# A change to a kernel

A Trainium2 kernel in raw Bass. Each change is traced through the code before it is run; then its result is given, and at the end why.

## The inputs

The reference program's inputs, by name, type and shape:

~~~text
x: float32 [4, 256, 256]
ctx_1024: float32 [4, 256, 128]
mask_BxS2_bf1: bool [4, 256]
L0_xattn_Wq: float32 [128, 128]
L0_xattn_bq: float32 [128]
L0_xattn_Wk: float32 [128, 128]
L0_xattn_bk: float32 [128]
L0_ffn_w_norm: float32 [256]
L0_ffn_w_gv: float32 [2048, 256]
L0_ffn_w_out: float32 [256, 1024]
L1_xattn_Wq: float32 [256, 2048]
L1_xattn_Wk: float32 [128, 1024]
L1_xattn_Wv: float32 [128, 1024]
L1_xattn_Wo: float32 [2048, 256]
L1_ffn_gate_w: float32 [256, 768]
L1_ffn_up_w: float32 [256, 768]
L1_ffn_down_w: float32 [768, 256]
L1_ffn_gate_scale: float32 [768]
L1_ffn_up_scale: float32 [768]
L1_ffn_down_scale: float32 [256]
~~~

## The kernel

This version passes the check below. Parts that the changes do not touch are left out, as marked.

~~~python
from contextlib import ExitStack
import concourse.bass as bass
from concourse import mybir
P = 128
F32 = mybir.dt.float32
F32R = mybir.dt.float32r
BF16 = mybir.dt.bfloat16
I32 = mybir.dt.int32
U8 = mybir.dt.uint8
ALU = mybir.AluOpType
ACT = mybir.ActivationFunctionType
AX = mybir.AxisListType
EPS = 1e-5
ROUND = 1.5 * 2.0**23
MASKED = 1e30
FP8_STEP = 1.5 * 2.0**20
FP8_LEAST = 2.0**-6
FP8_OVER = 3.4028e38 / 460.0
def xattn_ffn_kernel(nc, x, ctxT, mask, wq0T, bq, wk0T, bk, w_norm, wgvT, woutT, wq, wk, wv, wo,
                     w8, gate_scale, up_scale, down_scale, out):
    T, D = x.shape
    C = ctxT.shape[0]
    B, S = mask.shape
    NT = T // P
    TB = NT // B
    KD = D // P
    SC = S // P
    HID = woutT.shape[0]
    KH = HID // P
    HEADS = wq.shape[1] // P
    PAIRS = wk.shape[1] // P
    INNER = gate_scale.shape[1] * P
    KI = INNER // P
    TOK = TB * P
    HALF = T // 2
    TH = HALF // P
    RING = 2
    CHUNK = 1024
    EIGHTS = PAIRS // 2
    PIECE = w8.shape[1] // (B * EIGHTS)
    SCALE = float(P) ** -0.5
# ... lines 42 to 47 left out
    with ExitStack() as ctx:
        def sem(name):
            return ctx.enter_context(nc.semaphore(name))
        def tile(stack, name, shape, dt=F32):
            return stack.enter_context(nc.sbuf_tensor(name, shape, dt))
        xa = tile(ctx, "xa", [P, NT, D])
        xb = tile(ctx, "xb", [P, NT, D])
        ctx_hi = tile(ctx, "ctx_hi", [P, (B + 1) * S], F32R)
        ctx_lo = tile(ctx, "ctx_lo", [P, (B + 1) * S], F32R)
# ... lines 57 to 67 left out
        mask_all = tile(ctx, "mask_all", [P, B + 1, S + 1])
# ... lines 69 to 132 left out
        with ExitStack() as third:
# ... lines 134 to 136 left out
            v_lo = tile(third, "v_lo", [P, RING, SC, 2 * P], F32R)
            cs_hi = tile(third, "cs_hi", [P, S], F32R)
            cs_lo = tile(third, "cs_lo", [P, S], F32R)
            mask_now = tile(third, "mask_now", [P, S + 1])
            q_hi = tile(third, "q_hi", [P, 2 * TOK], F32R)
            q_lo = tile(third, "q_lo", [P, 2 * TOK], F32R)
# ... lines 143 to 150 left out
        xn4 = tile(ctx, "xn4", [P, TH, D])
        x4T_hi = tile(ctx, "x4T_hi", [P, KD, HALF], F32R)
        x4T_lo = tile(ctx, "x4T_lo", [P, KD, HALF], F32R)
        silu4 = tile(ctx, "silu4", [P, HALF])
        fuse = tile(ctx, "fuse", [P, HALF])
        f_hi = tile(ctx, "f_hi", [P, 2, HALF], F32R)
        f_lo = tile(ctx, "f_lo", [P, 2, HALF], F32R)
        pb = ctx.enter_context(nc.psum_tensor("pb", [P, 8, 512], F32))
        def bank(n):
            return pb[:, n, :]
        def bank16(n):
            return pb[:, n, :].bitcast(BF16)
        ld_w0, ld_wn, ld_mask, ld_scales = sem("ld_w0"), sem("ld_wn"), sem("ld_mask"), sem("ld_scales")
        ld_x = [sem(f"ld_x{b}") for b in range(B)]
        ld_wraw = [sem(f"ld_wraw{n}") for n in range(6)]
        ld_stage = [sem(f"ld_stage{n}") for n in range(2)]
        ld_eight = [sem(f"ld_eight{n}") for n in range(2)]
        stored = sem("stored")
        ident_zero, ident_done = sem("ident_zero"), sem("ident_done")
        filled = sem("filled")
        split_hi, split_lo = sem("split_hi"), sem("split_lo")
        w0hi_done, w0lo_done = sem("w0hi_done"), sem("w0lo_done")
        ld_ctx, ctx_hi_done, ctx_lo_done = [sem(f"ld_ctx{n}") for n in range(2)], sem("ctx_hi_done"), sem("ctx_lo_done")
        bn_done, mv_done = sem("bn_done"), sem("mv_done")
        ve1_done, ve2_done, ve3_done = sem("ve1_done"), sem("ve2_done"), sem("ve3_done")
        rstd1_done, rstd2_done, rstd3_done = sem("rstd1_done"), sem("rstd2_done"), sem("rstd3_done")
        qk_ps, qk_hi_done, qk_lo_done = sem("qk_ps"), sem("qk_hi_done"), sem("qk_lo_done")
        xn_done, xnT_ps, xnT_hi_done, xnT_lo_done = sem("xn_done"), sem("xnT_ps"), sem("xnT_hi_done"), sem("xnT_lo_done")
        e_ps, emax_done, exp1_done = sem("e_ps"), sem("emax_done"), sem("exp1_done")
        erec_done, norm1_done = sem("erec_done"), sem("norm1_done")
        aT_ps, aT_hi_done, aT_lo_done = sem("aT_ps"), sem("aT_hi_done"), sem("aT_lo_done")
        x1_ps, x1_done = sem("x1_ps"), sem("x1_done")
        wabs_done, wpart_done, wsum_ps, wmean_done = sem("wabs_done"), sem("wpart_done"), sem("wsum_ps"), sem("wmean_done")
        tern_sum, tern_clip, wgv8_done = sem("tern_sum"), sem("tern_clip"), sem("wgv8_done")
        wout8_done = sem("wout8_done")
        g_done, gmax_done, h_step, hr_done = sem("g_done"), sem("gmax_done"), sem("h_step"), sem("hr_done")
        hq_done, h0_done, base_done = sem("hq_done"), sem("h0_done"), sem("base_done")
        hqT_ps, hqT_done = sem("hqT_ps"), sem("hqT_done")
        gate_ps, value_ps, silu_done, u_done = sem("gate_ps"), sem("value_ps"), sem("silu_done"), sem("u_done")
        u_step, uqs_done, osc_done, ur_done, uq_done = sem("u_step"), sem("uqs_done"), sem("osc_done"), sem("ur_done"), sem("uq_done")
        uqT_ps, uqT_done, ffn_ps, x2_done = sem("uqT_ps"), sem("uqT_done"), sem("ffn_ps"), sem("x2_done")
        xn3_done, xT_ps, xT_hi_done, xT_lo_done = sem("xn3_done"), sem("xT_ps"), sem("xT_hi_done"), sem("xT_lo_done")
        mask_step = sem("mask_step")
        slot_done, maskslot_done = sem("slot_done"), sem("maskslot_done")
        q_ps, q_hi_done, q_lo_done = sem("q_ps"), sem("q_hi_done"), sem("q_lo_done")
        kv_ps, kv_hi_done, kv_lo_done = sem("kv_ps"), sem("kv_hi_done"), sem("kv_lo_done")
        s_ps, sm_done, exp_done, srec_done, norm_done, norm_v_done = (
            sem("s_ps"), sem("sm_done"), sem("exp_done"), sem("srec_done"), sem("norm_done"), sem("norm_v_done"))
        pT_ps, pT_hi_done, pT_lo_done = sem("pT_ps"), sem("pT_hi_done"), sem("pT_lo_done")
        oT_ps, oT_hi_done, oT_lo_done = sem("oT_ps"), sem("oT_hi_done"), sem("oT_lo_done")
        pool_passed, dve_passed = sem("pool_passed"), sem("dve_passed")
        attn_ps, x3_done = sem("attn_ps"), sem("x3_done")
        exp8_done, step8_done, sum8_done, near8_done, over8_done, w8_done = (
            sem("exp8_done"), sem("step8_done"), sem("sum8_done"), sem("near8_done"), sem("over8_done"), sem("w8_done"))
        xn4_done = sem("xn4_done")
        x4T_ps, x4T_hi_done, x4T_lo_done = sem("x4T_ps"), sem("x4T_hi_done"), sem("x4T_lo_done")
        g4_ps, u4_ps, silu4_done, fuse_done = sem("g4_ps"), sem("u4_ps"), sem("silu4_done"), sem("fuse_done")
        f_hi_done, f_lo_done, down_ps, dsc_done, y_done = sem("f_hi_done"), sem("f_lo_done"), sem("down_ps"), sem("dsc_done"), sem("y_done")
        WQ_PARTS = [(k, n) for n in range(HEADS * P // CHUNK) for k in range(KD)]
        SPLITS = [(wk, wk_hi[:], wk_lo[:]), (wv, wv_hi[:], wv_lo[:])]
        SPLITS += [(wq_v[:, k, n * CHUNK:(n + 1) * CHUNK], wq_hi[:, k, n * CHUNK:(n + 1) * CHUNK],
                    wq_lo[:, k, n * CHUNK:(n + 1) * CHUNK]) for k, n in WQ_PARTS]
        EARLY_SPLITS = len(SPLITS)
        HPC = CHUNK // D
        SPLITS += [(wo_v[:, h:h + HPC, :], wo_hi[:, h:h + HPC, :], wo_lo[:, h:h + HPC, :])
                   for h in range(0, HEADS, HPC)]
        NS = len(SPLITS)
        ABS_PARTS = 6
        ctx_raw = xb[:].rearrange("p t d -> p (t d)")[:, 0:B * S]
        CTX = B * S // 2
        def ctx_part(n):
            return slice(n * CTX, (n + 1) * CTX)
        def tiles(b):
            return slice(TB * b, TB * (b + 1))
        def kv_slot(i, k_tile, v_tile):
            if i % 2 == 0:
                return k_tile[:, (i // 2 + 1) % RING, :]
            return v_tile[:, ((i + 1) // 2) % RING, :, :].rearrange("p c n -> p (c n)")
        FREE8 = 2
        FREE = 1
        def staged(n):
            return stage[:, n % 2, :]
        def landed(eng, n):
            eng.wait_ge(ld_stage[n % 2], 16 * (n // 2 + 1))
        def as_f32(ap):
            return ap.bitcast(F32)
        block = ctx.enter_context(nc.Block())
        @block.sync
        def _(sp):
            for n in range(2):
                sp.dma_start(ctx_raw[:, ctx_part(n)], ctxT[:, ctx_part(n)]).then_inc(ld_ctx[n], 16)
            for b in range(B):
                sp.dma_start(xa[:, tiles(b), :], x_v[:, tiles(b), :]).then_inc(ld_x[b], 16)
            for n in range(4):
                sp.dma_start(wraw[:, n, :], wgv_v[:, n // 2, (n % 2) * CHUNK:(n % 2 + 1) * CHUNK]).then_inc(ld_wraw[n], 16)
            for n in range(2):
                sp.dma_start(wraw[:, 4 + n, :].rearrange("p (k n) -> p k n", n=D), wout_v[:, 4 * n:4 * n + 4, :]).then_inc(ld_wraw[4 + n], 16)
            sp.dma_start(wn[:], w_norm.rearrange("(a d) -> a d", a=1).broadcast_to([P, D])).then_inc(ld_wn, 16)
            sp.dma_start(dsc4[:], down_scale.rearrange("(a d) -> a d", a=1).broadcast_to([P, D])).then_inc(ld_scales, 16)
            for dst, src in ((gsc4, gate_scale), (usc4, up_scale)):
                sp.dma_start(dst[:], src).then_inc(ld_scales, 16)
            for n in range(NS):
                if n >= 2:
                    sp.wait_ge(split_hi, n - 1)
                    sp.wait_ge(split_lo, n - 1)
                dst = staged(n)
                if n >= EARLY_SPLITS:
                    dst = dst.rearrange("p (h d) -> p h d", d=D)
                sp.dma_start(dst, SPLITS[n][0]).then_inc(ld_stage[n % 2], 16)
            sp.wait_ge(split_hi, NS)
            sp.wait_ge(split_lo, NS)
            with sp.Fori(0, B) as b:
                for q in range(EIGHTS):
                    sp.wait_ge(sum8_done, b * EIGHTS + q + 1)
                    sp.dma_start(stage[:, q % 2, 0:PIECE], w8[:, bass.ds((b * EIGHTS + q) * PIECE, PIECE)]).then_inc(ld_eight[q % 2], 16)
            with sp.Fori(0, 2) as h:
                sp.wait_ge(y_done, (h + 1) * 2 + FREE)
                sp.dma_start(out_v[:, bass.ts(h, TH), :], xb[:, bass.ts(h, TH), :]).then_inc(stored, 16)
            sp.wait_ge(stored, 32)
        @block.gpsimd
        def _(pool):
            g = nc.gpsimd
            g.dma_start(mask_all[:, 0:B, 0:S], mask.rearrange("(a b) s -> a b s", a=1).broadcast_to([P, B, S])).then_inc(ld_mask, 16)
            g.memset(identf[:], 0.0).then_inc(ident_zero, 1)
            g.memset(nhalf[:], -0.5).then_inc(filled, 1)
            pool.wait_ge(ident_zero, 1)
            g.affine_select(out=identf[:], in_=identf[:], compare_op=ALU.not_equal, fill=1.0, base=0,
                            pattern=[[-1, P]], channel_multiplier=1).then_inc(ident_done, 1)
            pool.wait_ge(ident_done, 1)
            g.tensor_copy(identb[:], identf[:]).then_inc(ident_done, 1)
            def split(n):
                pool.wait_ge(split_hi, n + 1)
                raw, lo, hi = staged(n), SPLITS[n][2], SPLITS[n][1]
                if n >= EARLY_SPLITS:
                    raw = raw.rearrange("p (h d) -> p h d", d=D)
                g.tensor_tensor(lo, raw, as_f32(hi), ALU.subtract).then_inc(split_lo, 1)
            def power(planes, b, ve_done, rstd_done):
                pool.wait_ge(ve_done, b + 1)
                g.tensor_tensor(rstd[:, planes, tiles(b)], ve[:, planes, tiles(b)], nhalf[:, planes, tiles(b)], ALU.pow).then_inc(rstd_done, 1)
                pool.wait_ge(rstd_done, b + 1)
            def rows(dst, src, b, done):
                for t in range(TB):
                    tt = TB * b + t
                    g.tensor_scalar(dst[:, t, :], src[:, tt, :], nmean[:, tt:tt + 1], rstd[:, 0, tt:tt + 1],
                                    ALU.add, ALU.mult).then_inc(done, 1)
            def rows1(b):
                power(slice(0, 1), b, ve1_done, rstd1_done)
                if b >= 2:
                    pool.wait_ge(xnT_ps, b - 1)
                rows(xn1[:, b % 2, :, :], xa, b, xn_done)
            def probs1(b):
                pool.wait_ge(erec_done, b + 1)
                for t in range(SC):
                    g.tensor_scalar(pr[:, b % 2, t, :], pr[:, b % 2, t, :], erec[:, b, t:t + 1], 1.0,
                                    ALU.mult, ALU.mult).then_inc(norm1_done, 1)
            def base(b):
                power(slice(0, 2), b, ve2_done, rstd2_done)
                rows(xb[:, tiles(b), :], xa, b, h0_done)
                pool.wait_ge(h0_done, TB * (b + 1))
                g.tensor_tensor(xb[:, tiles(b), :], xb[:, tiles(b), :], xa[:, tiles(b), :], ALU.add).then_inc(base_done, 1)
            def quantised(b):
                pool.wait_ge(hr_done, b + 1)
                g.tensor_scalar(hq[:, b, :, :], gbuf[:, b % 2, :, :], -ROUND, 1.0, ALU.add, ALU.mult).then_inc(hq_done, 1)
            def ternary_out(n):
                pool.wait_ge(tern_clip, 4 + n + 1)
                g.tensor_scalar(wout8[:, 4 * n:4 * n + 4, :].rearrange("p k n -> p (k n)"), wraw[:, 4 + n, :], -ROUND, 1.0,
                                ALU.add, ALU.mult).then_inc(wout8_done, 1)
            pool.wait_ge(filled, 4)
            rows1(0)
            rows1(1)
# ... lines 321 to 329 left out
            quantised(1)
            split(0)
            ternary_out(0)
            ternary_out(1)
            def integers(j):
                if j >= 2:
                    pool.wait_ge(uqT_ps, j - 1)
                pool.wait_ge(ur_done, j + 1)
                g.tensor_scalar(uq[:, j % 2, :], ur[:], -ROUND, 1.0, ALU.add, ALU.mult).then_inc(uq_done, 1)
            def rows3(b):
                power(slice(0, 1), b, ve3_done, rstd3_done)
                if b >= 1:
                    pool.wait_ge(xT_ps, b)
                rows(xn3, xb, b, xn3_done)
            for j in range(NT):
                if j in (1, 2):
                    base(j + 1)
                integers(j)
                if j >= 4 and j % TB == 0:
                    rows3(j // TB - 2)
                if j in (1, 2):
                    quantised(j + 1)
                split(j + 1)
            rows3(B - 2)
            split(NS - 1)
            rows3(B - 1)
            def slots(b, b4):
                g.tensor_copy(cs_hi[:], as_f32(ctx_hi[:, bass.ts(b, S)])).then_inc(slot_done, 1)
                g.tensor_copy(cs_lo[:], as_f32(ctx_lo[:, bass.ts(b, S)])).then_inc(slot_done, 1)
            pool.wait_ge(xT_lo_done, B)
            slots(0, 0)
            pool.wait_ge(mask_step, 4)
            g.tensor_copy(mask_now[:], mask_all[:, 0, :]).then_inc(maskslot_done, 1)
            def normalise(count):
                pool.wait_ge(srec_done, count)
                pool.sem_inc(pool_passed, 1)
                for k in range(2):
                    g.tensor_scalar(sm[:, k, :], sm[:, k, :], srec[:, k:k + 1], mask_now[:, S:S + 1],
                                    ALU.mult, ALU.mult).then_inc(norm_done, 1)
            normalise(1)
            with pool.Fori(0, B) as b:
                for i in range(PAIRS):
                    if i == PAIRS - 2:
                        pool.wait_ge(kv_ps, b * PAIRS + PAIRS)
                        slots(b + 1, 0)
                    if i == PAIRS - 1:
                        pool.wait_ge(sm_done, b * (4 * PAIRS) + 4 * PAIRS)
                        pool.wait_ge(norm_done, b * (2 * PAIRS) + 2 * PAIRS)
                        pool.wait_ge(norm_v_done, b * (2 * PAIRS) + 2 * PAIRS)
                        g.tensor_copy(mask_now[:], mask_all[:, b + 1, :]).then_inc(maskslot_done, 1)
                    normalise(b * (2 * PAIRS) + 2 * (i + 1) + 1)
                    n = b * EIGHTS + i // 2
                    if i % 2 == 0:
                        pool.wait_ge(step8_done, n + 1)
                        g.tensor_tensor(sum8, stage[:, i // 2 % 2, 0:PIECE], step8, ALU.add).then_inc(sum8_done, 1)
                        pool.wait_ge(sum8_done, n + 1 + FREE8)
                        g.tensor_tensor(sum8, sum8, step8, ALU.subtract).then_inc(near8_done, 1)
                    else:
                        pool.wait_ge(over8_done, n + 1)
                        g.tensor_tensor(w8r[:, bass.ds(n * PIECE, PIECE)], sum8, step8, ALU.add).then_inc(w8_done, 1)
            pool.wait_ge(ve3_done, B + 1)
            g.tensor_tensor(rstd[:, 0, :], ve[:, 0, :], nhalf[:, 0, :], ALU.pow).then_inc(rstd3_done, 1)
        @block.scalar
        def _(act):
            a = nc.scalar
            def split(n):
                landed(act, n)
                raw = staged(n)
                if n >= EARLY_SPLITS:
                    raw = raw.rearrange("p (h d) -> p h d", d=D)
                a.activation(SPLITS[n][1], raw, ACT.Copy).then_inc(split_hi, 1)
            for n, w in enumerate((wq0T, wk0T)):
                act.dma_start(w0[:, n, :], w).then_inc(ld_w0, 16)
# ... lines 403 to 406 left out
            for n in range(2):
                act.wait_ge(ld_ctx[n], 16)
                a.activation(ctx_hi[:, ctx_part(n)], ctx_raw[:, ctx_part(n)], ACT.Copy).then_inc(ctx_hi_done, 1)
            def sums(n):
                act.wait_ge(ld_wraw[n], 16)
                if n >= 1:
                    act.wait_ge(wabs_done, n)
                a.activation(ur[:], wraw[:, n, :], ACT.Abs, accum_out=wabs[:, n:n + 1]).then_inc(wabs_done, 1)
            def projected1(b):
                act.wait_ge(qk_ps, b + 1)
                if b >= 2:
                    act.wait_ge(e_ps, b - 1)
                for n in range(2):
                    a.activation(qk_hi[:, b % 2, n * S:(n + 1) * S], bank(4 * (b % 2))[:, n * S:(n + 1) * S], ACT.Identity,
                                 bias=bqk[:, n:n + 1]).then_inc(qk_hi_done, 1)
            def rows1(b):
                act.wait_ge(xnT_ps, b + 1)
                if b >= 2:
                    act.wait_ge(x1_ps, b - 1)
                a.activation(xnT_hi[:, b % 2, :, :].rearrange("p k t -> p (k t)"), bank(4 * (b % 2) + 1), ACT.Copy).then_inc(xnT_hi_done, 1)
            def exps1(b):
                act.wait_ge(emax_done, b + 1)
                if b >= 2:
                    act.wait_ge(aT_ps, b - 1)
                for t in range(SC):
                    a.activation(pr[:, b % 2, t, :], bank(4 * (b % 2) + 2)[:, t * S:(t + 1) * S], ACT.Exp,
                                 bias=emax[:, b, t:t + 1], accum_out=esum[:, b, t:t + 1]).then_inc(exp1_done, 1)
            def probs1(b):
                act.wait_ge(aT_ps, b + 1)
                if b >= 1:
                    act.wait_ge(x1_ps, b)
                a.activation(aT_hi[:].rearrange("p k t -> p (k t)"), bank(4 * (b % 2) + 3), ACT.Copy).then_inc(aT_hi_done, 1)
# ... lines 439 to 458 left out
            def ternary(n):
                act.wait_ge(tern_clip, n + 1)
                a.activation(wgv8[:, n // 2, n % 2 * CHUNK:(n % 2 + 1) * CHUNK], wraw[:, n, :], ACT.Identity,
                             bias=minus_round[:]).then_inc(wgv8_done, 1)
# ... lines 463 to 492 left out
            def keys_or_values(count, i):
                act.wait_ge(kv_ps, count)
                a.activation(kv_slot(i, k_hi, v_hi), bank(7), ACT.Copy).then_inc(kv_hi_done, 1)
            def queries(count):
                act.wait_ge(q_ps, count)
                a.activation(q_hi[:], bank(0), ACT.Copy, scale=-SCALE).then_inc(q_hi_done, 1)
            def exps(done):
                for k in range(4):
                    act.wait_ge(sm_done, done + k + 1)
                    a.activation(sm[:, k, :], sm[:, k, :], ACT.Exp, bias=smin[:, k:k + 1], scale=-1.0,
                                 accum_out=ssum[:, k:k + 1]).then_inc(exp_done, 1)
# ... lines 504 to 532 left out
        def _(dve):
# ... lines 534 to 541 left out
            for t in (ctx_hi[:, B * S:], ctx_lo[:, B * S:]):
                v.memset(as_f32(t), 0.0).then_inc(filled, 1)
            for t in (xT_hi[:, :, B * TOK:], xT_lo[:, :, B * TOK:]):
                v.memset(as_f32(t), 0.0).then_inc(filled, 1)
            dve.wait_ge(w0hi_done, 1)
            v.tensor_tensor(w0_lo[:], w0[:], as_f32(w0_hi[:]), ALU.subtract).then_inc(w0lo_done, 1)
            for n in range(2):
                dve.wait_ge(ctx_hi_done, n + 1)
                v.tensor_tensor(ctx_lo[:, ctx_part(n)], ctx_raw[:, ctx_part(n)], as_f32(ctx_hi[:, ctx_part(n)]), ALU.subtract).then_inc(ctx_lo_done, 1)
            bn_count = [0]
            def stats(src, sl):
                for t in range(sl.start, sl.stop):
                    v.bn_stats(bnst[:, t, :], src[:, t, :]).then_inc(bn_done, 1)
                bn_count[0] += sl.stop - sl.start
                dve.wait_ge(bn_done, bn_count[0])
                for t in range(sl.start, sl.stop):
                    v.bn_aggr(mv[:, t, :], bnst[:, t, :]).then_inc(mv_done, 1)
                dve.wait_ge(mv_done, bn_count[0])
                v.tensor_scalar(nmean[:, sl], mv[:, sl, 0], -1.0, None, ALU.mult)
            def stats1(b):
                dve.wait_ge(ld_x[b], 16)
                stats(xa, tiles(b))
                v.tensor_scalar(ve[:, 0, tiles(b)], mv[:, tiles(b), 1], EPS, None, ALU.add).then_inc(ve1_done, 1)
            def qk_low(b):
                dve.wait_ge(qk_hi_done, 2 * (b + 1))
                for n in range(2):
                    cols = slice(n * S, (n + 1) * S)
                    v.scalar_tensor_tensor(qk_lo[:, b % 2, cols], bank(4 * (b % 2))[:, cols], bqk[:, n:n + 1],
                                           as_f32(qk_hi[:, b % 2, cols]), ALU.add, ALU.subtract).then_inc(qk_lo_done, 1)
            def rows1_low(b):
                dve.wait_ge(xnT_hi_done, b + 1)
                v.tensor_tensor(xnT_lo[:, b % 2, :, :].rearrange("p k t -> p (k t)"), bank(4 * (b % 2) + 1),
                                as_f32(xnT_hi[:, b % 2, :, :]).rearrange("p k t -> p (k t)"), ALU.subtract).then_inc(xnT_lo_done, 1)
            def maxima1(b):
                dve.wait_ge(e_ps, b + 1)
                v.tensor_reduce(emax[:, b, :], bank(4 * (b % 2) + 2).rearrange("p (t s) -> p t s", s=S), AX.X, ALU.max,
                                negate=True).then_inc(emax_done, 1)
            def inverse1(b):
                dve.wait_ge(exp1_done, SC * (b + 1))
                v.reciprocal(erec[:, b, :], esum[:, b, :]).then_inc(erec_done, 1)
            def probs1_low(b):
                dve.wait_ge(aT_hi_done, b + 1)
                if b >= 1:
                    dve.wait_ge(x1_ps, b)
                v.tensor_tensor(aT_lo[:].rearrange("p k t -> p (k t)"), bank(4 * (b % 2) + 3),
                                as_f32(aT_hi[:]).rearrange("p k t -> p (k t)"), ALU.subtract).then_inc(aT_lo_done, 1)
            def added1(b):
                dve.wait_ge(x1_ps, b + 1)
                sl = tiles(b)
                v.tensor_tensor(xa[:, sl, :].rearrange("p t d -> p (t d)"), bank(4 * (b % 2) + 3), xa[:, sl, :].rearrange("p t d -> p (t d)"),
                                ALU.add).then_inc(x1_done, 1)
            def weight_means():
                dve.wait_ge(wsum_ps, 1)
                for n, count in enumerate((D * 2 * HID, HID * D)):
                    v.tensor_scalar(wmean[:, n:n + 1], bank(5)[:, n:n + 1], 1.0 / count, EPS, ALU.mult, ALU.max).then_inc(wmean_done, 1)
                dve.wait_ge(wmean_done, 2)
                v.reciprocal(wscale[:], wmean[:]).then_inc(wmean_done, 1)
                dve.wait_ge(wmean_done, 3)
            def ternary(n):
                w = wraw[:, n, :]
                which = n // 4
                v.tensor_scalar(w, w, wscale[:, which:which + 1], ROUND, ALU.mult, ALU.add).then_inc(tern_sum, 1)
                dve.wait_ge(tern_sum, n + 1)
                v.tensor_scalar(w, w, ROUND + 1.0, ROUND - 1.0, ALU.min, ALU.max).then_inc(tern_clip, 1)
            def centred(b):
                sl = tiles(b)
                dve.wait_ge(x1_done, b + 1)
                stats(xa, sl)
                v.tensor_scalar(ve[:, 0, sl], mv[:, sl, 1], EPS, None, ALU.add)
                v.tensor_scalar(ve[:, 1, sl], mv[:, sl, 1], 1.0 + EPS, EPS * EPS, ALU.mult, ALU.add).then_inc(ve2_done, 1)
                if b == 0:
                    dve.wait_ge(ld_wn, 16)
                if b >= 2:
                    dve.wait_ge(hq_done, b - 1)
                for t in range(TB):
                    tt = TB * b + t
                    v.scalar_tensor_tensor(gbuf[:, b % 2, t, :], xa[:, tt, :], mv[:, tt, 0:1], wn[:], ALU.subtract, ALU.mult).then_inc(g_done, 1)
                dve.wait_ge(g_done, TB * (b + 1))
                v.tensor_reduce(hmax[:, sl], gbuf[:, b % 2, :, :], AX.X, ALU.max, apply_absolute_value=True).then_inc(gmax_done, 1)
            h_count = [0]
            def h_next(ins):
                h_count[0] += 1
                ins.then_inc(h_step, 1)
                dve.wait_ge(h_step, h_count[0])
            def scaled(b):
                sl = tiles(b)
                dve.wait_ge(gmax_done, b + 1)
                dve.wait_ge(rstd2_done, b + 1)
                h_next(v.tensor_tensor(hmax[:, sl], hmax[:, sl], rstd[:, 1, sl], ALU.mult))
                h_next(v.tensor_scalar(hstep[:, sl], hmax[:, sl], EPS, 1.0 / 127.0, ALU.max, ALU.mult))
                h_next(v.reciprocal(hrec[:, sl], hstep[:, sl]))
                h_next(v.tensor_tensor(hqs[:, sl], hrec[:, sl], rstd[:, 1, sl], ALU.mult))
                for t in range(TB):
                    tt = TB * b + t
                    ins = v.tensor_scalar(gbuf[:, b % 2, t, :], gbuf[:, b % 2, t, :], hqs[:, tt:tt + 1], ROUND, ALU.mult, ALU.add)
                ins.then_inc(hr_done, 1)
            def transposed(b):
                v.tensor_scalar(gsc[:, tiles(b)], hstep[:, tiles(b)], wmean[:, 0:1], None, ALU.mult)
                dve.wait_ge(hqT_ps, b + 1)
                if b >= 2:
                    dve.wait_ge(value_ps, TB * (b - 1))
                v.tensor_copy(hqT[:, b % 2, :, :].rearrange("p k t -> p (k t)"), bank16(1 if b == 0 else 7)[:, 0:KD * TOK]).then_inc(hqT_done, 1)
            u_count = [0]
            def u_next(ins):
                u_count[0] += 1
                ins.then_inc(u_step, 1)
                dve.wait_ge(u_step, u_count[0])
            def hidden(j):
                dve.wait_ge(silu_done, j + 1)
                dve.wait_ge(value_ps, j + 1)
                if j >= 2:
                    dve.wait_ge(ur_done, j - 1)
                v.tensor_tensor(u[j % 2], pb[:, 0:2, :].rearrange("p k n -> p (k n)"), sg[:], ALU.mult).then_inc(u_done, 1)
                dve.wait_ge(u_done, j + 1)
                one = slice(j, j + 1)
                u_next(v.tensor_reduce(umax[:, one], u[j % 2], AX.X, ALU.max, apply_absolute_value=True))
                u_next(v.tensor_scalar(ucl[:, one], umax[:, one], gsc[:, one], EPS, ALU.mult, ALU.max))
                u_next(v.reciprocal(urec[:, one], ucl[:, one]))
                v.tensor_scalar(uqs[:, one], urec[:, one], gsc[:, one], 127.0, ALU.mult, ALU.mult).then_inc(uqs_done, 1)
                v.tensor_scalar(osc[:, one], ucl[:, one], 1.0 / 127.0, wmean[:, 1:2], ALU.mult, ALU.mult).then_inc(osc_done, 1)
            def second(j):
                dve.wait_ge(ffn_ps, j + 1)
                dve.wait_ge(osc_done, j + 1)
                dve.wait_ge(base_done, j // TB + 1)
                v.scalar_tensor_tensor(xb[:, j, :], bank(6)[:, 0:D], osc[:, j:j + 1], xb[:, j, :], ALU.mult, ALU.add).then_inc(x2_done, 1)
            def third_stats(b):
                dve.wait_ge(x2_done, TB * (b + 1))
                stats(xb, tiles(b))
                v.tensor_scalar(ve[:, 0, tiles(b)], mv[:, tiles(b), 1], EPS, None, ALU.add).then_inc(ve3_done, 1)
            def third_low(b):
                dve.wait_ge(xT_hi_done, b + 1)
                cols = slice(b * TOK, (b + 1) * TOK)
                v.tensor_tensor(xT_lo[:, :, cols], bank(4).rearrange("p (k t) -> p k t", k=KD), as_f32(xT_hi[:, :, cols]),
                                ALU.subtract).then_inc(xT_lo_done, 1)
            stats1(0)
            stats1(1)
            qk_low(0)
            qk_low(1)
            maxima1(0)
            maxima1(1)
            rows1_low(0)
            inverse1(0)
            rows1_low(1)
            inverse1(1)
            stats1(2)
            probs1_low(0)
            qk_low(2)
            added1(0)
            probs1_low(1)
            stats1(3)
            maxima1(2)
            added1(1)
            inverse1(2)
            rows1_low(2)
            qk_low(3)
            probs1_low(2)
            centred(0)
            maxima1(3)
            dve.wait_ge(wabs_done, ABS_PARTS)
            v.tensor_reduce(wpart[:, 0:1], wabs[:, 0:4], AX.X, ALU.add).then_inc(wpart_done, 1)
            v.tensor_reduce(wpart[:, 1:2], wabs[:, 4:6], AX.X, ALU.add).then_inc(wpart_done, 1)
            added1(2)
            scaled(0)
# ... lines 705 to 711 left out
            ternary(3)
            probs1_low(3)
            centred(1)
            added1(3)
            scaled(1)
            hidden(0)
            ternary(4)
            ternary(5)
            for j in range(1, NT + 2):
                if j < NT:
                    hidden(j)
                if j >= 2:
                    second(j - 2)
                if j % TB == 1 and j + 1 < NT:
                    transposed(j // TB + 1)
                if 2 <= j <= 3:
                    scaled(j)
                if j <= 2:
                    centred(j + 1)
                if j >= 3 and j % TB == 1:
                    third_stats((j - 3) // TB)
                if j >= 5 and j % TB == 1:
                    third_low((j - 5) // TB)
            third_low(B - 1)
            dve.wait_ge(ld_mask, 16)
            v.tensor_reduce(mask_all[:, 0:B, S], mask_all[:, 0:B, 0:S], AX.X, ALU.max).then_inc(mask_step, 1)
            dve.wait_ge(mask_step, 1)
            v.tensor_scalar(mask_all[:, 0:B, 0:S], mask_all[:, 0:B, 0:S], -MASKED, MASKED, ALU.mult, ALU.add).then_inc(mask_step, 1)
            v.memset(mask_all[:, B, :], 0.0).then_inc(mask_step, 2)
            def q_low(count):
                dve.wait_ge(q_hi_done, count)
                v.scalar_tensor_tensor(q_lo[:], bank(0), -SCALE, as_f32(q_hi[:]), ALU.mult, ALU.subtract).then_inc(q_lo_done, 1)
            def kv_low(count, i):
                dve.wait_ge(kv_hi_done, count)
                v.tensor_tensor(kv_slot(i, k_lo, v_lo), bank(7), as_f32(kv_slot(i, k_hi, v_hi)), ALU.subtract).then_inc(kv_lo_done, 1)
            def masked(heads_done, mask_count):
                for k in range(4):
                    if k == 0:
                        dve.wait_ge(maskslot_done, mask_count)
                    if k % 2 == 0:
                        dve.wait_ge(s_ps, heads_done + k // 2 + 1)
                        dve.sem_inc(dve_passed, 1)
                    v.tensor_tensor_reduce(out=sm[:, k, :], in0=bank(1 + k // 2)[:, (k % 2) * S:(k % 2 + 1) * S],
                                           in1=mask_now[:, 0:S], scale=1.0, scalar=3.0e38, op0=ALU.add, op1=ALU.min,
                                           accum_out=smin[:, k:k + 1]).then_inc(sm_done, 1)
            def normalise(exps_before, sums_inverted):
                for h in range(2):
                    two = slice(2 * h, 2 * h + 2)
                    dve.wait_ge(exp_done, exps_before + 2 * (h + 1))
                    v.reciprocal(srec[:, two], ssum[:, two]).then_inc(srec_done, 1)
                dve.wait_ge(srec_done, sums_inverted)
                for k in (2, 3):
                    v.tensor_scalar(sm[:, k, :], sm[:, k, :], srec[:, k:k + 1], mask_now[:, S:S + 1],
                                    ALU.mult, ALU.mult).then_inc(norm_v_done, 1)
            kv_low(1, -2)
            q_low(1)
# ... lines 768 to 770 left out
            with dve.Fori(0, B) as b:
                for i in range(PAIRS):
                    q_low(b * PAIRS + i + 2)
                    for c in range(SC):
                        dve.wait_ge(pT_hi_done, b * (SC * PAIRS) + SC * i + c + 1)
                        v.tensor_tensor(pT_lo[:, c, :], bank(3 + c), as_f32(pT_hi[:, c, :]), ALU.subtract).then_inc(pT_lo_done, 1)
                    kv_low(b * PAIRS + i + 3, i)
                    masked(b * (2 * PAIRS) + 2 * (i + 1), b + (2 if i == PAIRS - 1 else 1))
                    normalise(b * (4 * PAIRS) + 4 * (i + 1), b * (2 * PAIRS) + 2 * (i + 2))
                    dve.wait_ge(oT_hi_done, b * PAIRS + i + 1)
                    v.tensor_tensor(oT_lo[:, i % 2, :], bank(5), as_f32(oT_hi[:, i % 2, :]), ALU.subtract).then_inc(oT_lo_done, 1)
                    n = b * EIGHTS + i // 2
                    if i % 2 == 0:
# ... lines 784 to 787 left out
                        dve.wait_ge(exp8_done, n + 1)
                        v.tensor_scalar(step8, step8, FP8_LEAST, FP8_STEP, ALU.max, ALU.mult).then_inc(step8_done, 1)
                    else:
                        dve.wait_ge(near8_done, n + 1)
                        v.tensor_scalar(step8, sum8, FP8_OVER, 0.0, ALU.mult, ALU.mult).then_inc(over8_done, 1)
                dve.wait_ge(attn_ps, b + 1)
                rows = xb[:, bass.ts(b, TB), :]
                v.tensor_tensor(rows, bank(6).rearrange("p (t d) -> p t d", d=D), rows, ALU.add).then_inc(x3_done, 1)
            dve.wait_ge(x3_done, B + FREE)
            stats(xb, slice(0, NT))
            v.tensor_scalar(ve[:, 0, :], mv[:, :, 1], EPS, None, ALU.add).then_inc(ve3_done, 1)
            dve.wait_ge(rstd3_done, B + 1)
            dve.wait_ge(ld_scales, 48)
            with dve.Fori(0, 2) as h:
                dve.wait_ge(y_done, h * 2 + FREE)
                for t in range(TH):
                    v.tensor_scalar(xn4[:, t, :], xb[:, h * TH + t, :], mv[:, h * TH + t, 0:1], rstd[:, 0, bass.ds(h * TH + t, 1)],
                                    ALU.subtract, ALU.mult).then_inc(xn4_done, 1)
                for k in range(KD):
                    dve.wait_ge(x4T_hi_done, h * KD + k + 1)
                    v.tensor_tensor(x4T_lo[:, k, :], bank(k), as_f32(x4T_hi[:, k, :]), ALU.subtract).then_inc(x4T_lo_done, 1)
                for i in range(KI):
                    dve.wait_ge(silu4_done, h * KI + i + 1)
                    dve.wait_ge(u4_ps, h * KI + i + 1)
                    if i >= 1:
                        dve.wait_ge(f_hi_done, h * KI + i)
                        dve.wait_ge(f_lo_done, h * KI + i)
                    v.scalar_tensor_tensor(fuse[:], bank(4 + i % 2), usc4[:, i:i + 1], silu4[:], ALU.mult, ALU.mult).then_inc(fuse_done, 1)
                    dve.wait_ge(f_hi_done, h * KI + i + 1)
                    v.tensor_tensor(f_lo[:, i % 2, :], fuse[:], as_f32(f_hi[:, i % 2, :]), ALU.subtract).then_inc(f_lo_done, 1)
                dve.wait_ge(down_ps, h + 1)
                for n in range(2):
                    y = pb[:, 6 + n, :].rearrange("p (t d) -> p t d", d=D)
                    v.tensor_tensor(xn4[:, 2 * n:2 * n + 2, :], y, dsc4[:].rearrange("p (a d) -> p a d", a=1).broadcast_to([P, 2, D]), ALU.mult).then_inc(dsc_done, 1)
                dve.wait_ge(dsc_done, h * 2 + 2 + FREE)
                for n in range(2):
                    rows = xb[:, bass.ds(h * TH + 2 * n, 2), :]
                    v.tensor_tensor(rows, xn4[:, 2 * n:2 * n + 2, :], rows, ALU.add).then_inc(y_done, 1)
        @block.tensor
        def _(pe):
            t_ = nc.tensor
            def product(dst, terms, start=True, stop=True, check=False):
                last = None
                n = len(terms) * 3
                k = 0
                for lh, ll, rh, rl in terms:
                    for a_, b_ in ((lh, rh), (lh, rl), (ll, rh)):
                        last = t_.matmul(dst, a_, b_, start=start and k == 0, stop=stop and k == n - 1,
                                         skip_group_check=check)
                        k += 1
                return last
            def project1(b):
                cols = slice(b * S, (b + 1) * S)
                if b >= 2:
                    pe.wait_ge(qk_lo_done, 2 * (b - 1))
                    pe.wait_ge(ctx_lo_done, 2)
                for n in range(2):
                    last = product(bank(4 * (b % 2))[:, n * S:(n + 1) * S],
                                   [(w0_hi[:, n, :], w0_lo[:, n, :], ctx_hi[:, cols], ctx_lo[:, cols])])
                last.then_inc(qk_ps, 1)
            def rows1(b):
                pe.wait_ge(xn_done, TB * (b + 1))
                if b >= 2:
                    pe.wait_ge(xnT_lo_done, b - 1)
                for k in range(KD):
                    for t in range(TB):
                        last = t_.transpose(bank(4 * (b % 2) + 1)[:, k * TOK + t * P:k * TOK + (t + 1) * P],
                                            xn1[:, b % 2, t, k * P:(k + 1) * P], identf[:])
                last.then_inc(xnT_ps, 1)
            def energy(b):
                pe.wait_ge(qk_lo_done, 2 * (b + 1))
                if b >= 2:
                    pe.wait_ge(exp1_done, SC * (b - 1))
                z = b % 2
                for t in range(SC):
                    q = slice(t * P, (t + 1) * P)
                    last = product(bank(4 * z + 2)[:, t * S:(t + 1) * S],
                                   [(qk_hi[:, z, q], qk_lo[:, z, q], qk_hi[:, z, S:], qk_lo[:, z, S:])])
                last.then_inc(e_ps, 1)
            def probs(b):
                pe.wait_ge(norm1_done, SC * (b + 1))
                if b >= 2:
                    pe.wait_ge(x1_done, b - 1)
                for k in range(SC):
                    for t in range(SC):
                        last = t_.transpose(bank(4 * (b % 2) + 3)[:, k * S + t * P:k * S + (t + 1) * P],
                                            pr[:, b % 2, t, k * P:(k + 1) * P], identf[:])
                last.then_inc(aT_ps, 1)
            def mix(b):
                pe.wait_ge(aT_lo_done, b + 1)
                pe.wait_ge(xnT_lo_done, b + 1)
                z = b % 2
                for t in range(TB):
                    rows = slice(t * P, (t + 1) * P)
                    last = product(bank(4 * z + 3)[:, t * D:(t + 1) * D],
                                   [(xnT_hi[:, z, k, rows], xnT_lo[:, z, k, rows], aT_hi[:, k, :], aT_lo[:, k, :])
                                    for k in range(KD)])
                last.then_inc(x1_ps, 1)
# ... lines 886 to 913 left out
            def hidden(j):
                pe.wait_ge(uq_done, j + 1)
                if j >= 1:
                    pe.wait_ge(uqT_done, j)
                for k in range(KH):
                    last = t_.transpose(bank16(5)[:, k * P:(k + 1) * P], uq[:, j % 2, k * P:(k + 1) * P], identb[:])
                last.then_inc(uqT_ps, 1)
            def ffn_out(j):
                pe.wait_ge(uqT_done, j + 1)
                if j == 0:
                    pe.wait_ge(wout8_done, 2)
                if j >= 1:
                    pe.wait_ge(x2_done, j)
                for k in range(KH):
                    last = t_.matmul(bank(6)[:, 0:D], uqT[:, k, :], wout8[:, k, :], start=k == 0, stop=k == KH - 1)
                last.then_inc(ffn_ps, 1)
            def rows3(b):
                pe.wait_ge(xn3_done, TB * (b + 1))
                if b >= 1:
                    pe.wait_ge(xT_lo_done, b)
                for k in range(KD):
                    for t in range(TB):
                        last = t_.transpose(bank(4)[:, k * TOK + t * P:k * TOK + (t + 1) * P],
                                            xn3[:, t, k * P:(k + 1) * P], identf[:])
                last.then_inc(xT_ps, 1)
# ... lines 939 to 970 left out
            for j in range(2, NT + 2):
# ... lines 972 to 974 left out
                ffn_out(j - 2)
                if j % TB == 0 and j + TB < NT:
                    integers(j // TB + 1)
                if j >= 5 and j % TB == 1:
                    rows3((j - 5) // TB)
            rows3(B - 1)
            def keys_values(i, free, slots):
                pe.wait_ge(slot_done, slots)
                if free is not None:
                    pe.wait_ge(kv_lo_done, free)
                    pe.wait_ge(kv_hi_done, free)
                if i % 2 == 0:
                    for n in range(2):
                        pair = (i + 2 + n) % PAIRS
                        cols = slice(pair * P, (pair + 1) * P)
                        last = product(bank(7)[:, n * S:(n + 1) * S], [(wk_hi[:, cols], wk_lo[:, cols], cs_hi[:], cs_lo[:])])
                else:
                    pair = (i + 1) % PAIRS
                    cols = slice(pair * P, (pair + 2) * P)
                    for c in range(SC):
                        rows = slice(c * P, (c + 1) * P)
                        last = product(bank(7)[:, c * 2 * P:(c + 1) * 2 * P],
                                       [(cs_hi[:, rows], cs_lo[:, rows], wv_hi[:, cols], wv_lo[:, cols])])
                last.then_inc(kv_ps, 1)
            def queries(i, b, free):
                if free is not None:
                    pe.wait_ge(q_lo_done, free)
                    pe.wait_ge(q_hi_done, free)
                tok = bass.ts(b, TOK)
                for h in range(2):
                    cols = slice((2 * i + h) * P, (2 * i + h + 1) * P)
                    last = product(bank(0)[:, h * TOK:(h + 1) * TOK],
                                   [(wq_hi[:, k, cols], wq_lo[:, k, cols], xT_hi[:, k, tok], xT_lo[:, k, tok]) for k in range(KD)])
                last.then_inc(q_ps, 1)
            def scores(i, q_count, free):
                slot, keys = (i // 2) % RING, slice(i % 2 * S, (i % 2 + 1) * S)
                pe.wait_ge(q_lo_done, q_count)
                pe.wait_ge(q_hi_done, q_count)
                if free is not None:
                    pe.wait_ge(sm_done, free)
                for h in range(2):
                    for t in range(TB):
                        rows = slice(h * TOK + t * P, h * TOK + (t + 1) * P)
                        last = product(bank(1 + h)[:, t * S:(t + 1) * S],
                                       [(q_hi[:, rows], q_lo[:, rows], k_hi[:, slot, keys], k_lo[:, slot, keys])])
                    last.then_inc(s_ps, 1)
            def attn_out(i, count):
                pe.wait_ge(oT_hi_done, count)
                pe.wait_ge(oT_lo_done, count + FREE)
                for h in range(2):
                    for t in range(TB):
                        rows = slice(h * TOK + t * P, h * TOK + (t + 1) * P)
                        head = 2 * i + h
                        last = product(bank(6)[:, t * D:(t + 1) * D],
                                       [(oT_hi[:, i % 2, rows], oT_lo[:, i % 2, rows], wo_hi[:, head, :], wo_lo[:, head, :])],
                                       start=head == 0 and t == 0, stop=head == HEADS - 1, check=True)
                return last
            pe.wait_ge(split_lo, NS)
            pe.wait_ge(filled, 8)
            keys_values(-2, None, 2)
            pe.wait_ge(x2_done, NT)
            queries(0, 0, None)
            keys_values(-1, 1, 2)
            scores(0, 1, None)
            with pe.Fori(0, B) as b:
                for i in range(PAIRS):
                    g0 = b * PAIRS + i
                    queries((i + 1) % PAIRS, b + (i + 1) // PAIRS, g0 + 1)
                    for c in range(SC):
                        if c == 0:
                            pe.wait_ge(norm_done, b * (2 * PAIRS) + 2 * (i + 1))
                            pe.wait_ge(norm_v_done, b * (2 * PAIRS) + 2 * (i + 1))
                            pe.wait_ge(pT_lo_done, b * (SC * PAIRS) + SC * i + FREE)
                        for k in range(4):
                            last = t_.transpose(bank(3 + c)[:, k * P:(k + 1) * P], sm[:, k, c * P:(c + 1) * P], identf[:])
                        last.then_inc(pT_ps, 1)
                    keys_values(i, g0 + 2, b * 2 + (4 if i + 2 >= PAIRS else 2))
                    scores((i + 1) % PAIRS, g0 + 2, b * (4 * PAIRS) + 4 * (i + 1))
                    for c in range(SC):
# ... lines 1054 to 1070 left out
            with pe.Fori(0, 2) as h:
# ... lines 1072 to 1078 left out
                for i in range(KI + 1):
# ... lines 1080 to 1090 left out
                    if i >= 1:
# ... lines 1092 to 1094 left out
                        for t in range(TH):
                            for part in (f_hi, f_lo):
                                last = t_.matmul(bank(6 + t // 2)[:, (t % 2) * D:(t % 2 + 1) * D], part[:, (i - 1) % 2, t * P:(t + 1) * P],
                                                 down8[:, i - 1, :], start=i == 1 and t % 2 == 0 and part is f_hi,
                                                 stop=i == KI and part is f_lo, skip_group_check=True)
                last.then_inc(down_ps, 1)
_ORDER = ["x", "ctxT", "mask", "wq0T", "bq", "wk0T", "bk", "w_norm", "wgvT", "woutT", "wq", "wk", "wv", "wo",
          "w8", "gate_scale", "up_scale", "down_scale"]
def kernel(**inputs):
# ... lines 1104 to 1107 left out
    def arr(name):
        return np.asarray(inputs[name])
    def rows_of(w):
        return w.reshape(-1, 128, w.shape[1]).transpose(1, 0, 2).reshape(128, -1)
# ... lines 1112 to 1128 left out
    for name in _ORDER:
        a = np.ascontiguousarray(host[name])
        arrays[f"in_{name}"] = a
        args.append(nc.dram_tensor(f"in_{name}", a.shape, mb.dt.from_np(a.dtype), kind="ExternalInput").ap())
    out = nc.dram_tensor("out", arrays["in_x"].shape, mb.dt.float32, kind="ExternalOutput").ap()
# ... lines 1134 to 1137 left out
~~~

## The check

Each version is built for the chip and then run in the instruction-level simulator with its race detector on. The run must end, and the outputs must be finite and agree with the reference within bounds. A version can fail by a data race, a semaphore race, a deadlock, NaN or inf, wrong values, a read of memory that it has not written, or a refusal by the build. The simulator fills memory that was never written with NaN and refuses most reads of bytes that still belong to an earlier tile.

## Change 1, to the kernel above

~~~diff
--- before.py
+++ after.py
@@ -349,17 +349,14 @@
                     rows3(j // TB - 2)
                 if j in (1, 2):
                     quantised(j + 1)
-                split(j + 1)
+                if j + 1 < NS - 2:
+                    split(j + 1)
             rows3(B - 2)
-            split(NS - 1)
             rows3(B - 1)
-            def slots(b, b4):
+            def slots(b):
                 g.tensor_copy(cs_hi[:], as_f32(ctx_hi[:, bass.ts(b, S)])).then_inc(slot_done, 1)
                 g.tensor_copy(cs_lo[:], as_f32(ctx_lo[:, bass.ts(b, S)])).then_inc(slot_done, 1)
-            pool.wait_ge(xT_lo_done, B)
-            slots(0, 0)
             pool.wait_ge(mask_step, 4)
-            g.tensor_copy(mask_now[:], mask_all[:, 0, :]).then_inc(maskslot_done, 1)
             def normalise(count):
                 pool.wait_ge(srec_done, count)
                 pool.sem_inc(pool_passed, 1)
@@ -371,7 +368,7 @@
                 for i in range(PAIRS):
                     if i == PAIRS - 2:
                         pool.wait_ge(kv_ps, b * PAIRS + PAIRS)
-                        slots(b + 1, 0)
+                        slots(b + 1)
                     if i == PAIRS - 1:
                         pool.wait_ge(sm_done, b * (4 * PAIRS) + 4 * PAIRS)
                         pool.wait_ge(norm_done, b * (2 * PAIRS) + 2 * PAIRS)
@@ -673,6 +670,15 @@
                 cols = slice(b * TOK, (b + 1) * TOK)
                 v.tensor_tensor(xT_lo[:, :, cols], bank(4).rearrange("p (k t) -> p k t", k=KD), as_f32(xT_hi[:, :, cols]),
                                 ALU.subtract).then_inc(xT_lo_done, 1)
+            def mask_values():
+                dve.wait_ge(ld_mask, 16)
+                v.tensor_reduce(mask_all[:, 0:B, S], mask_all[:, 0:B, 0:S], AX.X, ALU.max).then_inc(mask_step, 1)
+                dve.wait_ge(mask_step, 1)
+                v.tensor_scalar(mask_all[:, 0:B, 0:S], mask_all[:, 0:B, 0:S], -MASKED, MASKED, ALU.mult, ALU.add).then_inc(mask_step, 1)
+                v.memset(mask_all[:, B, :], 0.0).then_inc(mask_step, 2)
+            def split_low(n):
+                dve.wait_ge(split_hi, n + 1)
+                v.tensor_tensor(SPLITS[n][2], staged(n).rearrange("p (h d) -> p h d", d=D), as_f32(SPLITS[n][1]), ALU.subtract).then_inc(split_lo, 1)
             stats1(0)
             stats1(1)
             qk_low(0)
@@ -730,14 +736,17 @@
                     centred(j + 1)
                 if j >= 3 and j % TB == 1:
                     third_stats((j - 3) // TB)
+                if j == 5:
+                    mask_values()
                 if j >= 5 and j % TB == 1:
                     third_low((j - 5) // TB)
+                if j >= NT - 1 and j <= NT:
+                    split_low(NS - 2 + j - (NT - 1))
             third_low(B - 1)
-            dve.wait_ge(ld_mask, 16)
-            v.tensor_reduce(mask_all[:, 0:B, S], mask_all[:, 0:B, 0:S], AX.X, ALU.max).then_inc(mask_step, 1)
-            dve.wait_ge(mask_step, 1)
-            v.tensor_scalar(mask_all[:, 0:B, 0:S], mask_all[:, 0:B, 0:S], -MASKED, MASKED, ALU.mult, ALU.add).then_inc(mask_step, 1)
-            v.memset(mask_all[:, B, :], 0.0).then_inc(mask_step, 2)
+            v.tensor_copy(cs_hi[:], as_f32(ctx_hi[:, 0:S])).then_inc(slot_done, 1)
+            v.tensor_copy(cs_lo[:], as_f32(ctx_lo[:, 0:S])).then_inc(slot_done, 1)
+            dve.wait_ge(mask_step, 4)
+            v.tensor_copy(mask_now[:], mask_all[:, 0, :]).then_inc(maskslot_done, 1)
             def q_low(count):
                 dve.wait_ge(q_hi_done, count)
                 v.scalar_tensor_tensor(q_lo[:], bank(0), -SCALE, as_f32(q_hi[:]), ALU.mult, ALU.subtract).then_inc(q_lo_done, 1)
~~~

### Trace

1. The diff, hunk by hunk.
 - Pool loop: `split(j + 1)` is guarded by `j + 1 < NS - 2`, and `split(NS - 1)` goes. Buffers: `stage`, `wo_hi`, `wo_lo`. Semaphores: `split_hi`, `split_lo`.
 - Pool: `slots` loses an argument. The first slot copies (`cs_hi`, `cs_lo`, `slot_done`), the first `mask_now` copy (`maskslot_done`) and `wait_ge(xT_lo_done, B)` go. `wait_ge(mask_step, 4)` stays.
 - Pool Fori: the call is now `slots(b + 1)`.
 - Vector: `mask_values` and `split_low` are defined.
 - Vector loop: `mask_values()` at j == 5, `split_low` at j == NT-1 and NT.
 - Vector, after `third_low(B - 1)`: the mask computation leaves; the slot copies, a wait for `mask_step` 4 and the `mask_now` copy arrive.

2. Sizes. `bank(7)` holds two S-wide products in 512 columns, so S = 256; likewise D = 256, TB = 2, KD = 2, HPC = 4. `staged(0)` of width 1024 is paired with `wk_hi`, so PAIRS = 8 and HEADS = 16. SPLITS holds 2 + 4 + 4 entries: NS = 10, EARLY_SPLITS = 6. The old Pool code ran split 0, then 1..NT in the loop, then 9, which gives NT = 8 and B = 4.

3. Is each split done once? On Pool, j = 0 gives split 1, j = 6 gives split 7, and j = 7 would give 8, which is not below 8, so it is skipped. On Vector, j = 7 gives `split_low(8)` and j = 8 gives `split_low(9)`; j = 9 gives none. Total `split_lo` increments: 8 + 2 = 10, matching `pe.wait_ge(split_lo, NS)`. Both indices are at or above 6, so the unconditional rearrange to (h d) fits. The operands are SBUF fp32 or f32r views of shape [P, 4, 256], the form Pool used. The count is right.

4. Which increments can meet each wait on `split_lo`? Sync runs, for n from 2 to 9, `sp.wait_ge(split_hi, n - 1)` and `sp.wait_ge(split_lo, n - 1)`, then loads `stage[:, n % 2]`.
 - n = 8 waits for 7. Vector's first increment follows `split_hi` 9. Scalar's split 8 runs `landed(act, 8)`, so it needs load 8, which sits behind this wait. Only Pool's splits 0..6 can meet it.
 - n = 9 waits for 8, to be sure that split 7 has finished with `stage[:, 1]`. The possible increments are now Pool's split 7 and Vector's split 8. Load 8 needed only `split_lo` 7 and `split_hi` 7, so it may land in `stage[:, 0]` and be rounded by Scalar while Pool has not run split 7.

5. Is Pool's split 7 ordered before Vector's split 8 by another chain? Pool at j = 6 runs `integers(6)`, `rows3(1)`, `split(7)`. Vector at j = 7 runs `hidden(7)`, `second(5)`, `third_stats(2)`, `third_low(1)`, `split_low(8)`.
 - `hidden(7)` waits for `ur_done` 6, `silu_done` 8 and `value_ps` 8. None of these printed waits names work that Pool issues after split 7.
 - `second(5)` waits for `ffn_ps` 6, which goes back through `uqT_done` 6 and `uqT_ps` 6 to `uq_done` 6. That is `integers(5)`, before split 7.
 - `third_stats(2)` waits for `x2_done` 6, reached through `second(5)`.
 - `third_low(1)` waits for `xT_hi_done` 2, which follows `xT_ps` 2 and `xn3_done` 4. That is `rows3(1)`, which Pool issues just before split 7, not after.
 - `split_low(8)` itself waits for `split_hi` 9. Scalar's split 7 comes before it, but that orders only the high half; Pool's subtraction merely becomes allowed to start.
 No printed chain reaches Pool work later than split 7 (`integers(7)` would be the first). Scalar's call site for split 8 lies in omitted lines, and a wait there for the transpose of `integers(7)` could supply the order; that stays unseen.

6. Consequence on the printed lines: with seven Pool increments and Vector's split 8 done, `split_lo` is 8. Sync may pass and load 9 overwrites `stage[:, 1]` while Pool's split 7 still reads `raw` there. The wait counts two unordered incrementers, so the semaphore ambiguity comes first and the overwrite follows from it. The engines run independently and synchronise only through semaphores, as the Trainium skill's "The Big Picture" page says, so relative speed does not close this.

7. Do the later waits suffer? `sp.wait_ge(split_lo, NS)` and the TensorE wait for 10 need every increment, so they are unambiguous.

8. Can Vector block for ever in `split_low`? Scalar's split 8 had to come before Pool's `rows3(2)` in the old order, because Pool waited for `split_hi` 9 at j = 7. Scalar's split 9 had to come before `rows3(3)`. Even if split 9 sits after the third `xT_hi`, that needs `ve3_done` 3 and `xT_lo_done` 2, both given at Vector j = 7, and `x2_done` 7 from `second(6)`, which precedes `split_low(9)` at j = 8. No cycle appears.

9. `mask_values` at j = 5: `ld_mask` comes from a load at the start, the reduction finishes under `mask_step` 1 before the in-place rewrite, and the totals are 1 + 1 + 2 = 4. Vector waits for 4 before copying `mask_now`; Pool keeps its own wait before its reads of `mask_all`. Closed.

10. Slot copies on Vector: `ctx_hi` was waited for through `ctx_hi_done`. `ctx_lo` was written by Vector itself, and `project1(2)` waits for `ctx_lo_done` 2 and returns through `qk_ps` and `qk_hi_done` to `qk_low(2)`. As for the memory below `cs_hi`, Pool used to wait for `xT_lo_done` 4; Vector now follows `xT_hi_done` 4, which comes after the last `xn3` transpose. The remaining possible aliases are in omitted declarations.

11. `slot_done` and `maskslot_done` now also have two incrementers. Pool's `slots(1)` waits for `kv_ps` 8, and the first `kv_ps` needs `slot_done` 2, so Vector's two increments precede. Pool's first `mask_now` copy waits for `sm_done` 32, after `masked` waited for `maskslot_done` 1. Pool's `normalise(1)` reads `mask_now[:, S]` after `srec_done`, which follows `masked` on Vector. Both are ordered, unlike `split_lo`.

12. Weighing. Moved masks, slot copies and split counts hold. The one open place is `sp.wait_ge(split_lo, 8)`, where Pool's split 7 and Vector's split 8 appear able to stand in for each other. A detector of such waits should report it first, ahead of the possible overwrite of `stage[:, 1]`. The doubt is Scalar's unseen placement of split 8. The forecast is a semaphore race.

Verdict before the run: it fails with a semaphore race (chance of passing: 30 in 100).

### Result

The version failed with a semaphore race.

~~~text
SemaphoreRace: SP (I-93) waits for semaphore $123 split_lo >= 8, which can be met by Pool (I-296) (incremented it to 8) and also by DVE (I-1427) (incremented it to 9): on hardware the wait may pass after either.
~~~

## Trying a fix

Step 4 found it: SP's wait for `split_lo` >= 8 (load 9) can count Pool's split 7, the increment to 8, or DVE's first `split_low`, reported as the increment to 9. The repair can order DVE's increments after Pool's eight; a wait in `split_low` supplies that.

~~~diff
--- before.py
+++ after.py
@@ -679,4 +679,5 @@
             def split_low(n):
                 dve.wait_ge(split_hi, n + 1)
+                dve.wait_ge(split_lo, n)
                 v.tensor_tensor(SPLITS[n][2], staged(n).rearrange("p (h d) -> p h d", d=D), as_f32(SPLITS[n][1]), ALU.subtract).then_inc(split_lo, 1)
             stats1(0)
~~~

Before `split_low(8)` only Pool's eight increments can meet the wait for 8, so Vector's increments follow all that SP counts, and load 9 follows split 7. The totals stay at ten. No cycle appears: `third_low(1)` already needs Pool's `rows3(1)`, and split 7 then needs only `split_hi` 8, which the wait for 9 covers. The remaining risk is a hidden alias under `cs_hi` or `mask_now`, now written by Vector. Chance of passing: 82 in 100.

The patched version passed the check.

The pass confirms that ordering Vector's splits after Pool's eight increments removes the ambiguous wait, without a deadlock or a reported alias under `cs_hi` or `mask_now`; the patched version was not run on a chip. The patch cures the fault and keeps the moved work. It gives up the freedom of Vector's split 8 to run beside Pool's split 7. For split 9 the wait adds only Vector's own earlier increment.

## Why change 1 failed

Before the change, Pool alone incremented `split_lo`, in queue order, and that order protected the unchanged `sp.wait_ge(split_lo, n - 1)`. The deciding rule: an increment that a wait did not count, and that could stand in for one it counted, is safe only when it is ordered after the wait or after the increments that the wait counted.

The overview page of the Trainium skill adds that engines synchronise only through semaphores. On a chip, SP could load split 9 into `stage[:, 1]` while Pool's split 7 still reads it, spoiling `wo_lo`; that overwrite is not run.

The trace in hindsight. Steps 4 and 5 decided it, and they hold. The sizes recount as NS = 10, NT = 8, B = 4, with eight increments from Pool and two from Vector. Step 5 left Scalar's call site for split 8 open; the message settles that no sufficient order came from there. Step 8 inferred Scalar's order partly from the old Pool waits, and step 10 left aliases in omitted declarations open. The patched version keeps the moved slot and mask copies, so the check found no fault there.

To carry over. When part of a counted series of increments moves to another engine, recount every intermediate wait on that semaphore, not only the final total. Ask whether the new engine's increment can replace one the old engine still owes.
